# A change to a kernel

A Trainium2 kernel in raw Bass. Each change is traced through the code before it is run; then its result is given, and at the end why.

## The inputs

From the reference program:

~~~python
kernel_name = 'mk_adj_ffn_d1_adj_r2_c61a5a'
~~~

The reference program's inputs, by name, type and shape:

~~~text
x: float32 [8, 1024, 128]
adj: int32 [8, 1024, 1024]
L0_gnn_W: float32 [128, 128]
L0_gnn_a: float32 [1, 256]
L0_ffn_Wr: float32 [128, 8]
L0_ffn_br: float32 [8]
L0_ffn_W1: float32 [8, 128, 128]
L0_ffn_b1: float32 [8, 128]
L0_ffn_g1: float32 [8, 128]
L0_ffn_be1: float32 [8, 128]
L0_ffn_m1: float32 [8, 128]
L0_ffn_v1: float32 [8, 128]
L0_ffn_W2: float32 [8, 128, 128]
L0_ffn_b2: float32 [8, 128]
L0_ffn_g2: float32 [8, 128]
L0_ffn_be2: float32 [8, 128]
L0_ffn_m2: float32 [8, 128]
L0_ffn_v2: float32 [8, 128]
L0_ffn_Wo: float32 [8, 128, 128]
L0_ffn_bo: float32 [8, 128]
~~~

## The kernel

This version passes the check below. Parts that the changes do not touch are left out, as marked.

~~~python
from contextlib import ExitStack
import concourse.bass as bass
from concourse import mybir
P = 128
F32 = mybir.dt.float32
F32R = mybir.dt.float32r
BF16 = mybir.dt.bfloat16
I32 = mybir.dt.int32
ALU = mybir.AluOpType
ACT = mybir.ActivationFunctionType
AX_X = mybir.AxisListType.X
LN_EPS = 1e-5
BN_EPS = 1e-3
SLOPE = 0.2
MASKED = 1e30
LAG = 3
def gat_moe(nc, x, adj, gnn_W, gnn_a, Wr, br, W1, b1, g1, be1, m1, v1, W2, b2, g2, be2, m2, v2, Wo, bo, out):
    B, N, D = x.shape
    E, _, H = W1.shape
    U = N // P
    NT = N // P
    assert B == 8 and U == 8 and E == 8 and D == P and H == P
    TOK = B * P
    HALF = TOK // 2
# ... lines 25 to 27 left out
    with ctx:
        def sb(name, shape, dt=F32):
            return ctx.enter_context(nc.sbuf_tensor(name, shape, dt))
        def sem(name):
            return ctx.enter_context(nc.semaphore(name))
        ident = sb("ident", [P, P])
        minus_half = sb("minus_half", [P, 2 * E])
        big = sb("big", [P, 1])
        neg_r = sb("neg_r", [P, B, N])
        neg_r02 = sb("neg_r02", [P, B, N])
        neg_l08 = sb("neg_l08", [P, B * U])
        h_all = sb("h_all", [P, B, NT, D])
        adj_t = sb("adj_t", [P, 2, N], I32)
        x_t = sb("x_t", [P, 4, D])
        mask = sb("mask", [P, N], BF16)
        score = sb("score", [P, N])
        probs = sb("probs", [P, N])
        probsT = sb("probsT", [P, NT, P])
        row_min = sb("row_min", [P, 2])
        row_sum = sb("row_sum", [P, 2])
        row_rcp = sb("row_rcp", [P, 2])
        x1 = sb("x1", [P, 3 * TOK])
        stats = sb("stats", [P, 6])
        pro_stats = sb("pro_stats", [P, NT, 6])
        pro_mv = sb("pro_mv", [P, 2, NT, 2])
        pro_var = sb("pro_var", [P, 2, NT])
        pro_rstd = sb("pro_rstd", [P, NT])
        mean_var = sb("mean_var", [P, B, 2])
        var_eps = sb("var_eps", [P, B])
        rstd = sb("rstd", [P, B])
        xn_y = sb("xn_y", [P, TOK])
        xT_hi = sb("xT_hi", [P, TOK], F32R)
        xT_lo = sb("xT_lo", [P, TOK], F32R)
        hidden = sb("hidden", [P, 2, TOK])
        a1, a2 = hidden[:, 0], hidden[:, 1]
        a1_hi = sb("a1_hi", [P, TOK], F32R)
        a1_lo = sb("a1_lo", [P, TOK], F32R)
        a2_hi = sb("a2_hi", [P, TOK], F32R)
        a2_lo = sb("a2_lo", [P, TOK], F32R)
# ... lines 67 to 69 left out
        W2_hi = sb("W2_hi", [P, E * H], F32R)
        W2_lo = sb("W2_lo", [P, E * H], F32R)
# ... lines 72 to 97 left out
        yc_T = sb("yc_T", [P, P])
        pro_x = hidden
        pro_xn = xn_y
        pro_xnT = x1[:, TOK:2 * TOK]
        s2_b = xn_y[:]
        W1_raw = x1[:, 2 * TOK:3 * TOK]
        Wo_raw = h_all[:, B - 1]
        W2_raw = route_b[:].rearrange("p e h -> p (e h)")
        bank = ctx.enter_context(nc.psum_tensor("bank", [P, 8, 512], F32))
        za = bank[:, 0:2, :].rearrange("p a n -> p (a n)")
        zb = bank[:, 2:4, :].rearrange("p a n -> p (a n)")
        yb = bank[:, 4:6, :].rearrange("p a n -> p (a n)")
# ... lines 110 to 112 left out
        adj_loaded = [sem(f"adj_loaded{i}") for i in range(2)]
# ... lines 114 to 119 left out
        consts = sem("consts")
# ... lines 121 to 130 left out
        s2_ready = sem("s2_ready")
        W1_hi_ready = sem("W1_hi_ready")
        W2_scaled = sem("W2_scaled")
        W2_hi_ready = sem("W2_hi_ready")
        Wo_hi_ready = sem("Wo_hi_ready")
        W1_lo_ready = sem("W1_lo_ready")
        W2_lo_ready = sem("W2_lo_ready")
        Wo_lo_ready = sem("Wo_lo_ready")
        yc_psum = sem("yc_psum")
        yc_ready = sem("yc_ready")
        pst = sem("pst")
        pag = sem("pag")
        pve = sem("pve")
        prs = sem("prs")
        pxn = sem("pxn")
        pT = sem("pT")
        pTc = sem("pTc")
        ph = sem("ph")
        phc = sem("phc")
        pl = sem("pl")
        pr = sem("pr")
        prc = sem("prc")
        pr02 = sem("pr02")
        mask_ready = sem("mask_ready")
        e_ready = sem("e_ready")
        score_ready = sem("score_ready")
# ... lines 157 to 165 left out
        rstd_ready = sem("rstd_ready")
        xn_ready = sem("xn_ready")
# ... lines 168 to 185 left out
        yc2_ready = sem("yc2_ready")
        y_ready = sem("y_ready")
# ... lines 188 to 195 left out
        hi2_ready = sem("hi2_ready")
        lo2_ready = sem("lo2_ready")
        z3_done = sem("z3_done")
        def runs(first, last, v):
            return not isinstance(v, int) or first <= v <= last
        def turn(u, s, lag):
            return (u - 1, s - lag) if s >= lag else (u - 2, s - lag + E)
        def early(u, s):
            return isinstance(u, int) and u == 1 and s < LAG
        def await_turns(eng, semaphore, value):
            if not isinstance(value, int) or value > 0:
                eng.wait_ge(semaphore, value)
        def over_groups(eng, body, last):
            body(1)
            with eng.Fori(2, U) as u:
                body(u)
            for u in range(U, last + 1):
                body(u)
        block = ctx.enter_context(nc.Block())
        @block.sync
        def _(sp):
            def load_tile(u, s, wait):
                n = 8 * u + s
                if wait:
                    sp.wait_ge(mask_ready, n - 1)
                sp.dma_start(adj_t[:, s % 2, :], adj[s, bass.ds(u * P, P), :]).then_inc(adj_loaded[s % 2], 16)
                if not isinstance(n, int) or n >= 4:
                    sp.wait_ge(x1_ready, n - 3)
                sp.dma_start(x_t[:, s % 4, :], x[s, bass.ds(u * P, P), :]).then_inc(xt_loaded[s % 4], 16)
            def load_batch(b):
                if b >= 2:
                    sp.wait_ge(pxn, b - 1)
                sp.dma_start(pro_x[:, b % 2, :].rearrange("p (t d) -> p t d", d=D), x_tiles[b]).then_inc(
                    prox_loaded[b % 2], 16)
            load_batch(0)
            sp.sem_inc(stored, 16)
            sp.dma_start(W_sb[:], gnn_W).then_inc(gnn_loaded, 16)
            sp.dma_start(a_cols[:], gnn_a.rearrange("o (c p) -> p (o c)", c=2), allow_slow_non_contiguous=True).then_inc(gnn_loaded, 16)
            load_batch(1)
            for s in range(2):
                load_tile(0, s, False)
            sp.wait_ge(rows_clear, 1)
            for i, v in enumerate((v1, v2, g1, g2, b1, b2, m1, m2, be1, be2)):
                sp.dma_start(prm_rows[i * E:(i + 1) * E, :], v).then_inc(prm_loaded, 16)
            sp.dma_start(W1_raw.rearrange("p (e h) -> p e h", e=E), W1.rearrange("e d h -> d e h")).then_inc(w_loaded, 16)
            sp.dma_start(route_b[:], W2.rearrange("e d h -> d e h")).then_inc(w_loaded, 16)
            sp.dma_start(Wo_raw, Wo.rearrange("e h d -> h e d")).then_inc(w_loaded, 16)
            sp.dma_start(Wr_sb[:], Wr).then_inc(w_loaded, 16)
            sp.dma_start(br_b[:], br.partition_broadcast(P)).then_inc(w_loaded, 16)
            sp.dma_start(bo_sb[:], bo).then_inc(w_loaded, 16)
            for b in range(2, B):
                load_batch(b)
                load_tile(0, b, True)
            def store(g):
                sp.wait_ge(out_ready, g + 1)
                slot = x1[:, bass.ds((g % 3) * TOK, TOK)].rearrange("p (b d) -> p b d", b=B)
                sp.dma_start(out_groups[g] if isinstance(g, int) else
                             out_groups[bass.ds(g, 1)].rearrange("t p b d -> (t p) b d"), slot).then_inc(stored, 16)
            for s in range(8):
                load_tile(1, s, True)
            with sp.Fori(2, U) as u:
                for s in range(8):
                    load_tile(u, s, True)
                store(u - 2)
            store(U - 2)
            store(U - 1)
            sp.wait_ge(stored, 16 * (U + 1))
        @block.gpsimd
        def _(pool):
            nc.gpsimd.memset(ident[:], 0.0).then_inc(consts, 1)
            nc.gpsimd.memset(minus_half[:], -0.5).then_inc(consts, 1)
            nc.gpsimd.memset(big[:], MASKED).then_inc(consts, 1)
            nc.gpsimd.memset(prm_rows[:], 0.0).then_inc(rows_clear, 1)
            nc.gpsimd.memset(t2_diag[:], 0.0).then_inc(consts, 1)
            pool.wait_ge(consts, 4)
            nc.gpsimd.affine_select(out=ident[:], in_=ident[:], compare_op=ALU.not_equal, fill=1.0, base=0,
                                    pattern=[[-1, P]], channel_multiplier=1).then_inc(ident_ready, 1)
            tt = nc.gpsimd.tensor_tensor
            def score_table(b):
                pool.wait_ge(prc, b + 1)
                nc.gpsimd.tensor_scalar(neg_r02[:, b], neg_r[:, b], SLOPE, 1.0, ALU.mult, ALU.mult).then_inc(pr02, 1)
            def batch_normalise(b):
                pool.wait_ge(pve, b + 1)
                if b >= 1:
                    pool.wait_ge(pxn, b)
                tt(pro_rstd[:], pro_var[:, b % 2], minus_half[:, 0:NT], ALU.pow).then_inc(prs, 1)
                pool.wait_ge(prs, b + 1)
                if b >= 1:
                    pool.wait_ge(pT, 2 * b)
                for t in range(NT):
                    last = nc.gpsimd.tensor_scalar(pro_xn[:, t * D:(t + 1) * D], pro_x[:, b % 2, t * D:(t + 1) * D],
                                                   pro_mv[:, b % 2, t, 0:1], pro_rstd[:, t:t + 1], ALU.subtract, ALU.mult)
                last.then_inc(pxn, 1)
            batch_normalise(0)
            batch_normalise(1)
            score_table(0)
            batch_normalise(2)
            score_table(1)
            pair = [prm[:, 2 * E * i:2 * E * (i + 1)] for i in range(5)]
            pool.wait_ge(prm_ready, 1)
            nc.gpsimd.tensor_scalar(bn_t[:], pair[0], BN_EPS, None, ALU.add).then_inc(bn_step, 1)
            pool.wait_ge(bn_step, 1)
            tt(bn_s[:], bn_t[:], minus_half[:], ALU.pow).then_inc(bn_step, 1)
            pool.wait_ge(bn_step, 2)
            tt(bn_s[:], bn_s[:], pair[1], ALU.mult).then_inc(bn_step, 1)
            tt(bn_t[:], pair[2], pair[3], ALU.subtract).then_inc(bn_step, 1)
            pool.wait_ge(bn_step, 4)
            tt(bn_t[:], bn_t[:], bn_s[:], ALU.mult).then_inc(bn_step, 1)
            pool.wait_ge(bn_step, 5)
            tt(bn_t[:], bn_t[:], pair[4], ALU.add).then_inc(bn_step, 1)
            pool.wait_ge(bn_step, 6)
            nc.gpsimd.tensor_scalar(neg_t2[:], bn_t[:, E:2 * E], -1.0, None, ALU.mult).then_inc(bn_step, 1)
            nc.gpsimd.tensor_copy(t2_diag[:, 0:E * E:E + 1], bn_t[:, E:2 * E]).then_inc(bn_step, 1)
            for b in range(3, B):
                batch_normalise(b)
                score_table(b - 1)
                if b == 5:
                    pool.wait_ge(Wo_hi_ready, 1)
                    tt(Wo_lo[:], Wo_raw.rearrange("p e d -> p (e d)"), Wo_hi[:].bitcast(F32), ALU.subtract).then_inc(Wo_lo_ready, 1)
                if b == 6:
                    pool.wait_ge(W1_hi_ready, 1)
                    tt(W1_lo[:], W1_raw, W1_hi[:].bitcast(F32), ALU.subtract).then_inc(W1_lo_ready, 1)
            score_table(B - 1)
            pool.wait_ge(s2_ready, 1)
            tt(W2_raw, W2_raw, s2_b, ALU.mult).then_inc(W2_scaled, 1)
            pool.wait_ge(W2_hi_ready, 1)
            tt(W2_lo[:], W2_raw, W2_hi[:].bitcast(F32), ALU.subtract).then_inc(W2_lo_ready, 1)
            def group_rstd(g):
                pool.wait_ge(var_ready, g + 1)
                await_turns(pool, xn_ready, g)
                nc.gpsimd.tensor_tensor(rstd[:], var_eps[:], minus_half[:, 0:B], ALU.pow).then_inc(rstd_ready, 1)
            def group_sum(g):
                pool.wait_ge(xn_ready, g + 1)
                await_turns(pool, meanT_psum, g)
                tt(node_sum[:], xn_y[:, 0:TOK // 2], xn_y[:, TOK // 2:TOK], ALU.add).then_inc(sum_step, 1)
                pool.wait_ge(sum_step, 3 * g + 1)
                tt(node_sum[:, 0:TOK // 4], node_sum[:, 0:TOK // 4], node_sum[:, TOK // 4:TOK // 2], ALU.add).then_inc(sum_step, 1)
                pool.wait_ge(sum_step, 3 * g + 2)
                tt(node_sum[:, 0:P], node_sum[:, 0:P], node_sum[:, P:2 * P], ALU.add).then_inc(sum_step, 1)
            def iteration(u):
                for s in range(8):
                    if s == 1 and runs(0, U - 1, u - 1):
                        group_rstd(u - 1)
                    if s == 2 and runs(0, U - 1, u - 1):
                        group_sum(u - 1)
                    ge, e = turn(u, s, LAG + 1)
                    if runs(0, U - 1, ge):
                        pool.wait_ge(hi2_ready, E * ge + e + 1)
                        tt(a2_lo[:], a2, a2_hi[:].bitcast(F32), ALU.subtract).then_inc(lo2_ready, 1)
            over_groups(pool, iteration, U + 1)
        @block.scalar
        def _(act):
            def relu1(u, s):
                g, e = turn(u, s, LAG)
                if not runs(0, U - 1, g):
                    return
                k = E * g + e
                act.wait_ge(z1_ready, k + 1)
                await_turns(act, lo1_ready, k)
                nc.scalar.activation(a1, za, ACT.Relu, bias=bn_t[:, e:e + 1], scale=bn_s[:, e:e + 1]).then_inc(a1_ready, 1)
            def hi1(u, s):
                g, e = turn(u, s, LAG)
                if not runs(0, U - 1, g):
                    return
                k = E * g + e
                act.wait_ge(a1_ready, k + 1)
                await_turns(act, z2_ready, k)
                nc.scalar.activation(a1_hi[:], a1, ACT.Copy).then_inc(hi1_ready, 1)
            def hi2(u, s):
                g, e = turn(u, s, LAG + 1)
                if not runs(0, U - 1, g):
                    return
                k = E * g + e
                act.wait_ge(a2_ready, k + 1)
                await_turns(act, z3_done, k)
                nc.scalar.activation(a2_hi[:], a2, ACT.Copy).then_inc(hi2_ready, 1)
            def copy_pT(u, s, half):
                b = (s - 1) % 8
                m = 8 * u + s - 1
                if not runs(0, 8 * U - 1, m):
                    return
                act.wait_ge(pt_psum, 2 * m + half + 1)
                if half == 0:
                    await_turns(act, o_ready, m)
                nc.scalar.activation(probsT[:, 4 * half:4 * half + 4].rearrange("p t i -> p (t i)"), ptb, ACT.Copy).then_inc(pt_copied, 1)
            def add_edges(u, s):
                if not runs(0, U - 1, u):
                    return
                n = 8 * u + s
                act.wait_ge(adj_loaded[s % 2], 16 * (4 * u + s // 2 + 1))
                await_turns(act, score_ready, n)
                nc.scalar.activation(mask[:], adj_t[:, s % 2, :], ACT.Relu, bias=big[:, 0:1], scale=-MASKED).then_inc(mask_ready, 1)
            def exponentials(u, s):
                if not runs(0, U - 1, u):
                    return
                n = 8 * u + s
                act.wait_ge(score_ready, n + 1)
                await_turns(act, pt_psum, 2 * n)
                nc.scalar.activation(probs[:], score[:], ACT.Exp, bias=row_min[:, s % 2:s % 2 + 1], scale=-1.0,
                                     accum_out=row_sum[:, s % 2:s % 2 + 1]).then_inc(p_ready, 1)
            def step(u, s):
                    n = 8 * u + s
                    g = u - 1
                    if s == LAG + 1 and runs(0, U - 1, g):
                        act.wait_ge(rb_psum, g + 1)
                        await_turns(act, a2_ready, 8 * g)
                        nc.scalar.activation(route_b[:].rearrange("p e f -> p (e f)"), zb, ACT.Copy).then_inc(rb_ready, 1)
                    copy_pT(u, s, 0)
                    if early(u, s):
                        copy_pT(u, s, 1)
                    add_edges(u, s)
                    relu1(u, s)
                    if s == LAG and runs(0, U - 1, g):
                        act.wait_ge(meanT_psum, g + 1)
                        nc.scalar.activation(meanT[:], ob[:, 0:P], ACT.Copy).then_inc(meanT_ready, 1)
                    if not early(u, s):
                        copy_pT(u, s, 1)
                    hi1(u, s)
                    if s == LAG - 1 and runs(0, U - 1, g):
                        act.wait_ge(xT_psum, g + 1)
                        nc.scalar.activation(xT_hi[:], za, ACT.Copy).then_inc(xhi_ready, 1)
                    if s == LAG and runs(0, U - 1, g):
                        act.wait_ge(loff_ready, g + 1)
                        nc.scalar.activation(route_e[:], logit_off[:], ACT.Exp, accum_out=route_sum[:]).then_inc(re_ready, 1)
                    exponentials(u, s)
                    hi2(u, s)
            for b in range(B + 1):
                if b >= 1:
                    copy_pT(0, b - 1, 0)
                for i in range(2 if b < B else 0):
                    act.wait_ge(pT, 2 * b + i + 1)
                    if b >= 1 and i == 0:
                        act.wait_ge(ph, b)
                    half = slice(i * HALF, (i + 1) * HALF)
                    nc.scalar.activation(pro_xnT[:, half], za[:, half], ACT.Copy).then_inc(pTc, 1)
                if b == B:
                    act.wait_ge(s2_psum, 1)
                    nc.scalar.activation(s2_b, za, ACT.Copy).then_inc(s2_ready, 1)
                if b >= 1:
                    if b == 1:
                        act.wait_ge(consts, 4)
                    add_edges(0, b - 1)
                    copy_pT(0, b - 1, 1)
                if b < B:
                    act.wait_ge(pl, 2 * b + 2)
                    if b == B - 1:
                        act.wait_ge(Wo_lo_ready, 1)
                    nc.scalar.activation(h_all[:, b], pro_h[:, :, 0:D], ACT.Copy).then_inc(phc, 1)
                if b == 5:
                    act.wait_ge(yc_psum, 1)
                    nc.scalar.activation(y_const[:], bank[0:E, 0, 0:D], ACT.Copy).then_inc(yc_ready, 1)
                if b >= 1:
                    exponentials(0, b - 1)
                if b < B:
                    act.wait_ge(pr, b + 1)
                    nc.scalar.activation(neg_r[:, b], za, ACT.Copy).then_inc(prc, 1)
                if b == 1:
                    act.wait_ge(prm_psum, 1)
                    nc.scalar.activation(prm[:], bank[:, 6, 0:10 * E], ACT.Copy).then_inc(prm_ready, 1)
                if b == 4:
                    act.wait_ge(w_loaded, 16 * 6)
                    nc.scalar.activation(Wo_hi[:], Wo_raw.rearrange("p e d -> p (e d)"), ACT.Copy).then_inc(Wo_hi_ready, 1)
                if b == 5:
                    nc.scalar.activation(W1_hi[:], W1_raw, ACT.Copy).then_inc(W1_hi_ready, 1)
            def iteration(u):
                for s in range(8):
                    if u is not None and not (isinstance(u, int) and u > U and s > 5):
                        step(u, s)
                    if isinstance(u, int) and u == 1 and s == 0:
                        act.wait_ge(W2_scaled, 1)
                        nc.scalar.activation(W2_hi[:], W2_raw, ACT.Copy).then_inc(W2_hi_ready, 1)
            over_groups(act, iteration, U + 1)
        @block.vector
        def _(dve):
# ... lines 470 to 474 left out
            def batch(b):
                return pro_x[:, b % 2, :].rearrange("p (t d) -> p t d", d=D)
            def batch_stats(b):
                dve.wait_ge(prox_loaded[b % 2], 16 * (b // 2 + 1))
                for t in range(NT):
                    last = v.bn_stats(pro_stats[:, t, :], batch(b)[:, t, :])
                last.then_inc(pst, 1)
                dve.wait_ge(pst, b + 1)
                if b >= 2:
                    dve.wait_ge(pxn, b - 1)
                for t in range(NT):
                    last = v.bn_aggr(pro_mv[:, b % 2, t, :], pro_stats[:, t, :])
                last.then_inc(pag, 1)
                dve.wait_ge(pag, b + 1)
                v.tensor_scalar(pro_var[:, b % 2], pro_mv[:, b % 2, :, 1], LN_EPS, None, ALU.add).then_inc(pve, 1)
            def batch_scores(b):
                dve.wait_ge(ph, b + 1)
                v.tensor_scalar(neg_r_col[:], pro_h[:, :, D + 1], -1.0, None, ALU.mult).then_inc(pl, 1)
                v.tensor_scalar(neg_l08[:, b * U:(b + 1) * U], pro_h[:, :, D], -(1.0 - SLOPE), None, ALU.mult).then_inc(pl, 1)
            def x1_tile(um, b):
                return x1[:, bass.ds((um % 3) * TOK + b * D, D)]
            def gate2(u, s):
# ... lines 497 to 500 left out
                dve.wait_ge(z2_ready, k + 1)
                await_turns(dve, lo2_ready, k)
                if e == 0:
                    dve.wait_ge(rb_ready, ge + 1)
                v.scalar_tensor_tensor(a2.rearrange("p (b f) -> p b f", b=B),
                                       zb.rearrange("p (b f) -> p b f", b=B), neg_t2[:, e:e + 1],
                                       route_b[:, e:e + 1, :].to_broadcast([P, B, P]),
                                       ALU.max, ALU.mult).then_inc(a2_ready, 1)
            def step(u, s):
                    g = u - 1
# ... lines 511 to 516 left out
                    if old:
# ... lines 518 to 522 left out
                        v.scalar_tensor_tensor(x1_tile(um, b2_), ob[:, 0:D], row_rcp[:, c:c + 1], x_t[:, b2_ % 4, :],
                                               ALU.mult, ALU.add).then_inc(x1_ready, 1)
                    if old:
                        dve.wait_ge(x1_ready, m2_ + 1)
                        await_turns(dve, mv_ready, m2_)
                        if b2_ == 0:
                            await_turns(dve, xn_ready, um)
                    if live:
                        await_turns(dve, p_ready, n)
                        v.scalar_tensor_tensor(score[:], neg_r[:, s], neg_l08[:, bass.ds(s * U + u, 1)], neg_r02[:, s],
                                               ALU.add, ALU.min).then_inc(e_ready, 1)
                    if old:
                        v.bn_stats(stats[:], x1_tile(um, b2_)).then_inc(stats_ready, 1)
                        dve.wait_ge(stats_ready, m2_ + 1)
                    if live:
                        dve.wait_ge(e_ready, n + 1)
                        dve.wait_ge(mask_ready, n + 1)
                    m = n - 1
                    if runs(0, 8 * U - 1, m):
                        dve.wait_ge(p_ready, m + 1)
                        v.reciprocal(row_rcp[:, 1 - c:2 - c], row_sum[:, 1 - c:2 - c]).then_inc(rcp_ready, 1)
                    if old:
                        v.bn_aggr(mean_var[:, b2_, :], stats[:]).then_inc(mv_ready, 1)
                    if live:
                        v.tensor_tensor_reduce(score[:], score[:], mask[:], 1.0, 3e38, ALU.add, ALU.min,
                                               row_min[:, c:c + 1]).then_inc(score_ready, 1)
                    if s == 1 and runs(0, U - 1, g):
                        dve.wait_ge(mv_ready, 8 * g + 8)
                        v.tensor_scalar(var_eps[:], mean_var[:, :, 1], LN_EPS, None, ALU.add).then_inc(var_ready, 1)
                    if s == LAG and runs(0, U - 1, g):
                        dve.wait_ge(lg_psum, g + 1)
                        await_turns(dve, loff_ready, g)
                        v.scalar_tensor_tensor(logits[:], za[:, 0:E], 1.0 / B, br_b[:], ALU.mult, ALU.add).then_inc(lg_ready, 1)
                    if s == LAG and runs(0, U - 1, g):
                        dve.wait_ge(lg_ready, g + 1)
                        v.reduce_max(logit_max[:], logits[:], AX_X).then_inc(lmax_ready, 1)
                        dve.wait_ge(lmax_ready, g + 1)
                        v.tensor_scalar(logit_off[:], logits[:], logit_max[:], None, ALU.subtract).then_inc(loff_ready, 1)
                    gate2(u, s)
                    if s == LAG and runs(0, U - 1, g):
                        dve.wait_ge(re_ready, g + 1)
                        await_turns(dve, route_ready, g)
                        v.reciprocal(route_rcp[:], route_sum[:]).then_inc(rr_ready, 1)
                        dve.wait_ge(rr_ready, g + 1)
                        v.tensor_scalar(route[:], route_e[:], route_rcp[:], None, ALU.mult).then_inc(route_ready, 1)
                    ge, e = turn(u, s, LAG)
                    if runs(0, U - 1, ge):
                        k = E * ge + e
                        dve.wait_ge(hi1_ready, k + 1)
                        v.tensor_tensor(a1_lo[:], a1, a1_hi[:].bitcast(F32), ALU.subtract).then_inc(lo1_ready, 1)
                    if s == LAG - 1 and runs(0, U - 1, g):
                        dve.wait_ge(xhi_ready, g + 1)
                        v.tensor_tensor(xT_lo[:], za, xT_hi[:].bitcast(F32), ALU.subtract).then_inc(xlo_ready, 1)
                    if s == LAG + 2 and runs(0, U - 1, u - 2):
                        dve.wait_ge(yT_psum, u - 1)
                        slot = x1[:, bass.ds(((u - 2) % 3) * TOK, TOK)]
                        v.tensor_tensor(slot, slot, za, ALU.add).then_inc(out_ready, 1)
                    if s == LAG + 3 and runs(0, U - 1, g):
                        dve.wait_ge(rT_psum, g + 1)
                        v.tensor_copy(routeT[:], za[0:E, 0:P]).then_inc(rT_ready, 1)
                    if s == LAG + 4 and runs(0, U - 1, g):
                        dve.wait_ge(yc2_psum, g + 1)
                        await_turns(dve, y_ready, g)
                        v.tensor_copy(yc_T[:], za[:, 0:P]).then_inc(yc2_ready, 1)
                    if s == LAG - 2 and runs(0, U - 1, g):
                        dve.wait_ge(rstd_ready, g + 1)
                        for b in range(B):
                            last = v.tensor_scalar(xn_y[:, b * D:(b + 1) * D], x1_tile(g, b), mean_var[:, b, 0:1],
                                                   rstd[:, b:b + 1], ALU.subtract, ALU.mult)
                        last.then_inc(xn_ready, 1)
                    if s == LAG + 1 and runs(0, U - 1, u - 2):
                        dve.wait_ge(z3_done, 8 * (u - 1))
                        dve.wait_ge(yc2_ready, u - 1)
                        v.tensor_tensor(xn_y[:].rearrange("p (b f) -> p b f", b=B), yb.rearrange("p (b f) -> p b f", b=B),
                                        yc_T[:].unsqueeze(1).to_broadcast([P, B, P]), ALU.add).then_inc(y_ready, 1)
            batch_stats(0)
            batch_stats(1)
            for b in range(B + 1):
                if b >= 1:
                    dve.wait_ge(pr02, b)
                    step(0, b - 1)
                if b < B:
                    batch_scores(b)
                if b + 2 < B:
                    batch_stats(b + 2)
            dve.wait_ge(pxn, B)
            def iteration(u):
                for s in range(8):
                    if not (isinstance(u, int) and u > U and s > 5):
                        step(u, s)
            over_groups(dve, iteration, U + 1)
        @block.tensor
        def _(pe):
# ... lines 616 to 620 left out
            def three(z, w_hi, w_lo, a_hi, a_lo, clear=True, close=True):
                for w, a, first, final in ((w_hi, a_hi, clear, False), (w_hi, a_lo, False, False), (w_lo, a_hi, False, close)):
                    for i in range(2):
                        last = mm(z[:, i * HALF:(i + 1) * HALF], w, a[:, i * HALF:(i + 1) * HALF], start=first, stop=final)
                return last
            def transpose_group(src, done):
                for b in range(B):
                    last = nc.tensor.transpose(za[:, b * P:(b + 1) * P], src[:, b * P:(b + 1) * P], ident[:])
                last.then_inc(done, 1)
            def layer1(u, s):
                g, e = turn(u, s, LAG)
# ... lines 632 to 642 left out
                if s == 0 and runs(0, U - 1, u - 2):
                    pe.wait_ge(yc2_ready, u - 1)
                await_turns(pe, a1_ready, k)
                w = slice(e * H, (e + 1) * H)
                three(za, W1_hi[:, w], W1_lo[:, w], xT_hi[:], xT_lo[:]).then_inc(z1_ready, 1)
                return k
            def transpose_probs(u, s, half):
                m = 8 * u + s - 1
                if not runs(0, 8 * U - 1, m):
                    return
                if half == 0:
                    pe.wait_ge(p_ready, m + 1)
                await_turns(pe, pt_copied, 2 * m + half)
                for t in range(4):
                    q = 4 * half + t
                    last = nc.tensor.transpose(ptb[:, t * P:(t + 1) * P], probs[:, q * P:(q + 1) * P], ident[:])
                last.then_inc(pt_psum, 1)
            def layer3(u, s):
                g, e = turn(u, s, LAG + 2)
                if not runs(0, U - 1, g):
                    return
                k = E * g + e
                pe.wait_ge(lo2_ready, k + 1)
                if e == 0:
                    await_turns(pe, y_ready, g)
                w = slice(e * D, (e + 1) * D)
                three(yb, Wo_hi[:, w], Wo_lo[:, w], a2_hi[:], a2_lo[:], e == 0, e == E - 1).then_inc(z3_done, 1)
            def layer2(u, s):
                g, e = turn(u, s, LAG + 1)
                if not runs(0, U - 1, g):
                    return
                k = E * g + e
                pe.wait_ge(lo1_ready, k + 1)
                await_turns(pe, a2_ready, k)
                if e == 0:
                    pe.wait_ge(rb_ready, g + 1)
                w = slice(e * H, (e + 1) * H)
                three(zb, W2_hi[:, w], W2_lo[:, w], a1_hi[:], a1_lo[:]).then_inc(z2_ready, 1)
            def attend(u, s, halves=(0, 1)):
# ... lines 682 to 686 left out
                for i in halves:
# ... lines 688 to 694 left out
                    if i == 1:
                        last.then_inc(o_ready, 1)
            def step(u, s):
                    g = u - 1
                    mine = runs(0, U - 1, g)
                    transpose_probs(u, s, 0)
                    k1 = layer1(u, s)
                    if s == LAG and mine:
                        pe.wait_ge(sum_step, 3 * g + 3)
                        await_turns(pe, x1_ready, 8 * u + s - 1 if runs(0, 8 * U, 8 * u + s - 1) else 8 * U)
                        nc.tensor.transpose(ob[:, 0:P], node_sum[:, 0:P], ident[:]).then_inc(meanT_psum, 1)
                    layer2(u, s)
                    transpose_probs(u, s, 1)
                    if s >= LAG - 1 and s != LAG + 1 and k1 is not None:
                        pe.wait_ge(a1_ready, k1 + 1)
                    if s == LAG - 1 and mine:
                        pe.wait_ge(xn_ready, g + 1)
                        transpose_group(xn_y, xT_psum)
                    if s == LAG and mine:
                        pe.wait_ge(meanT_ready, g + 1)
                        mm(za[:, 0:E], meanT[:], Wr_sb[:], start=True, stop=True).then_inc(lg_psum, 1)
                    if s == LAG + 2 and runs(0, U - 1, u - 2):
                        pe.wait_ge(y_ready, u - 1)
                        transpose_group(xn_y, yT_psum)
                    if s == LAG + 3 and mine:
                        mm(za[0:E, 0:P], route[:], ident[:], start=True, stop=True).then_inc(rT_psum, 1)
                    if s == LAG + 4 and mine:
                        pe.wait_ge(rT_ready, g + 1)
                        mm(za[:, 0:P], y_const[:], routeT[:], start=True, stop=True).then_inc(yc2_psum, 1)
                    layer3(u, s)
                    attend(u, s)
                    if s == LAG and mine:
                        pe.wait_ge(route_ready, g + 1)
                        await_turns(pe, a2_ready, 8 * g)
                        for e in range(E):
                            last = nc.tensor.transpose(zb[:, e * P:(e + 1) * P], route[:, e:e + 1].to_broadcast([P, P]), ident[:])
                        last.then_inc(rb_psum, 1)
            for b in range(B + 1):
                if b >= 1:
                    if b == 2:
                        pe.wait_ge(prm_ready, 1)
                    transpose_probs(0, b - 1, 0)
                if b < B:
                    pe.wait_ge(pxn, b + 1)
                    if b == 0:
                        pe.wait_ge(WT_ready, 1)
                        pe.wait_ge(wl_ready, 1)
                    else:
                        pe.wait_ge(prc, b)
                    for t in range(NT):
                        last = nc.tensor.transpose(za[:, t * P:(t + 1) * P], pro_xn[:, t * D:(t + 1) * D], ident[:])
                        if t % 4 == 3:
                            last.then_inc(pT, 1)
                else:
                    pe.wait_ge(bn_step, 8)
                    pe.wait_ge(prc, B)
                    for e in range(E):
                        last = nc.tensor.transpose(za[:, e * P:(e + 1) * P], bn_s[:, E + e:E + e + 1].to_broadcast([P, P]), ident[:])
                    last.then_inc(s2_psum, 1)
                if b >= 1:
                    transpose_probs(0, b - 1, 1)
                if b < B:
                    if b >= 1:
                        pe.wait_ge(phc, b)
                    for t in range(NT):
                        if t % 4 == 0:
                            pe.wait_ge(pTc, 2 * b + t // 4 + 1)
                        last = mm(pro_h[:, t, 0:D + 2], pro_xnT[:, t * P:(t + 1) * P], W_aug[:, 0:D + 2], start=True, stop=True)
                    last.then_inc(ph, 1)
                if b == 5:
                    pe.wait_ge(bn_step, 8)
# ... lines 766 to 771 left out
                if b < B:
# ... lines 773 to 775 left out
                    for t in range(NT):
                        last = nc.tensor.transpose(za[:, t * P:(t + 1) * P], neg_r_col[:, t:t + 1].to_broadcast([P, P]), ident[:])
                    last.then_inc(pr, 1)
                if b >= 1:
                    attend(0, b - 1, (1,))
# ... lines 781 to 783 left out
            def iteration(u):
                for s in range(8):
                    if isinstance(u, int) and u == 1 and s == LAG:
                        pe.wait_ge(W1_lo_ready, 1)
                        pe.wait_ge(s2_ready, 1)
                    if isinstance(u, int) and u == 1 and s == LAG + 1:
                        pe.wait_ge(W2_lo_ready, 1)
                        pe.wait_ge(Wo_lo_ready, 1)
                        pe.wait_ge(yc_ready, 1)
                    if not (isinstance(u, int) and u > U and s > 5):
                        step(u, s)
            over_groups(pe, iteration, U + 1)
_INS = ["x", "adj", "L0_gnn_W", "L0_gnn_a", "L0_ffn_Wr", "L0_ffn_br", "L0_ffn_W1", "L0_ffn_b1", "L0_ffn_g1",
        "L0_ffn_be1", "L0_ffn_m1", "L0_ffn_v1", "L0_ffn_W2", "L0_ffn_b2", "L0_ffn_g2", "L0_ffn_be2", "L0_ffn_m2",
        "L0_ffn_v2", "L0_ffn_Wo", "L0_ffn_bo"]
def kernel(**inputs):
# ... lines 800 to 804 left out
    for name in _INS:
        a = np.ascontiguousarray(inputs[name])
        arrays["in_" + name] = a
        args.append(nc.dram_tensor("in_" + name, a.shape, mybir.dt.from_np(a.dtype), kind="ExternalInput").ap())
    out = nc.dram_tensor("out_0", arrays["in_x"].shape, F32, kind="ExternalOutput").ap()
# ... lines 810 to 813 left out
~~~

## The check

Each version is built for the chip and then run in the instruction-level simulator with its race detector on. The run must end, and the outputs must be finite and agree with the reference within bounds. A version can fail by a data race, a semaphore race, a deadlock, NaN or inf, wrong values, a read of memory that it has not written, or a refusal by the build. The simulator fills memory that was never written with NaN and refuses most reads of bytes that still belong to an earlier tile.

## Change 1, to the kernel above

~~~diff
--- before.py
+++ after.py
@@ -32,14 +32,13 @@
             return ctx.enter_context(nc.semaphore(name))
         ident = sb("ident", [P, P])
         minus_half = sb("minus_half", [P, 2 * E])
-        big = sb("big", [P, 1])
         neg_r = sb("neg_r", [P, B, N])
         neg_r02 = sb("neg_r02", [P, B, N])
         neg_l08 = sb("neg_l08", [P, B * U])
         h_all = sb("h_all", [P, B, NT, D])
         adj_t = sb("adj_t", [P, 2, N], I32)
         x_t = sb("x_t", [P, 4, D])
-        mask = sb("mask", [P, N], BF16)
+        mask = sb("mask", [P, 2, N], BF16)
         score = sb("score", [P, N])
         probs = sb("probs", [P, N])
         probsT = sb("probsT", [P, NT, P])
@@ -52,6 +51,7 @@
         pro_mv = sb("pro_mv", [P, 2, NT, 2])
         pro_var = sb("pro_var", [P, 2, NT])
         pro_rstd = sb("pro_rstd", [P, NT])
+        pro_shift = sb("pro_shift", [P, NT])
         mean_var = sb("mean_var", [P, B, 2])
         var_eps = sb("var_eps", [P, B])
         rstd = sb("rstd", [P, B])
@@ -142,6 +142,7 @@
         pag = sem("pag")
         pve = sem("pve")
         prs = sem("prs")
+        psh = sem("psh")
         pxn = sem("pxn")
         pT = sem("pT")
         pTc = sem("pTc")
@@ -224,7 +225,7 @@
                 sp.dma_start(x_t[:, s % 4, :], x[s, bass.ds(u * P, P), :]).then_inc(xt_loaded[s % 4], 16)
             def load_batch(b):
                 if b >= 2:
-                    sp.wait_ge(pxn, b - 1)
+                    sp.wait_ge(pxn, 2 * b - 2)
                 sp.dma_start(pro_x[:, b % 2, :].rearrange("p (t d) -> p t d", d=D), x_tiles[b]).then_inc(
                     prox_loaded[b % 2], 16)
             load_batch(0)
@@ -264,33 +265,36 @@
         def _(pool):
             nc.gpsimd.memset(ident[:], 0.0).then_inc(consts, 1)
             nc.gpsimd.memset(minus_half[:], -0.5).then_inc(consts, 1)
-            nc.gpsimd.memset(big[:], MASKED).then_inc(consts, 1)
             nc.gpsimd.memset(prm_rows[:], 0.0).then_inc(rows_clear, 1)
             nc.gpsimd.memset(t2_diag[:], 0.0).then_inc(consts, 1)
-            pool.wait_ge(consts, 4)
+            pool.wait_ge(consts, 3)
             nc.gpsimd.affine_select(out=ident[:], in_=ident[:], compare_op=ALU.not_equal, fill=1.0, base=0,
                                     pattern=[[-1, P]], channel_multiplier=1).then_inc(ident_ready, 1)
             tt = nc.gpsimd.tensor_tensor
             def score_table(b):
                 pool.wait_ge(prc, b + 1)
                 nc.gpsimd.tensor_scalar(neg_r02[:, b], neg_r[:, b], SLOPE, 1.0, ALU.mult, ALU.mult).then_inc(pr02, 1)
-            def batch_normalise(b):
+            def batch_rstd(b):
                 pool.wait_ge(pve, b + 1)
                 if b >= 1:
-                    pool.wait_ge(pxn, b)
+                    pool.wait_ge(pxn, 2 * b)
                 tt(pro_rstd[:], pro_var[:, b % 2], minus_half[:, 0:NT], ALU.pow).then_inc(prs, 1)
-                pool.wait_ge(prs, b + 1)
-                if b >= 1:
-                    pool.wait_ge(pT, 2 * b)
-                for t in range(NT):
-                    last = nc.gpsimd.tensor_scalar(pro_xn[:, t * D:(t + 1) * D], pro_x[:, b % 2, t * D:(t + 1) * D],
-                                                   pro_mv[:, b % 2, t, 0:1], pro_rstd[:, t:t + 1], ALU.subtract, ALU.mult)
-                last.then_inc(pxn, 1)
-            batch_normalise(0)
-            batch_normalise(1)
+            def await_edges(u, s):
+                if not runs(0, U - 1, u):
+                    return
+                pool.wait_ge(adj_loaded[s % 2], 16 * (4 * u + s // 2 + 1))
+                await_turns(pool, score_ready, 8 * u + s - 1)
+            def edges(u, s):
+                if runs(0, U - 1, u):
+                    nc.gpsimd.tensor_scalar(mask[:, s % 2], adj_t[:, s % 2, :], 0, MASKED, ALU.is_equal, ALU.mult).then_inc(mask_ready, 1)
+            batch_rstd(0)
+            batch_rstd(1)
+            await_edges(0, 0)
+            edges(0, 0)
             score_table(0)
-            batch_normalise(2)
-            score_table(1)
+            batch_rstd(2)
+            await_edges(0, 1)
+            edges(0, 1)
             pair = [prm[:, 2 * E * i:2 * E * (i + 1)] for i in range(5)]
             pool.wait_ge(prm_ready, 1)
             nc.gpsimd.tensor_scalar(bn_t[:], pair[0], BN_EPS, None, ALU.add).then_inc(bn_step, 1)
@@ -307,19 +311,20 @@
             nc.gpsimd.tensor_scalar(neg_t2[:], bn_t[:, E:2 * E], -1.0, None, ALU.mult).then_inc(bn_step, 1)
             nc.gpsimd.tensor_copy(t2_diag[:, 0:E * E:E + 1], bn_t[:, E:2 * E]).then_inc(bn_step, 1)
             for b in range(3, B):
-                batch_normalise(b)
-                score_table(b - 1)
+                score_table(b - 2)
+                batch_rstd(b)
+                await_edges(0, b - 1)
+                edges(0, b - 1)
                 if b == 5:
                     pool.wait_ge(Wo_hi_ready, 1)
                     tt(Wo_lo[:], Wo_raw.rearrange("p e d -> p (e d)"), Wo_hi[:].bitcast(F32), ALU.subtract).then_inc(Wo_lo_ready, 1)
                 if b == 6:
                     pool.wait_ge(W1_hi_ready, 1)
                     tt(W1_lo[:], W1_raw, W1_hi[:].bitcast(F32), ALU.subtract).then_inc(W1_lo_ready, 1)
+            score_table(B - 2)
+            await_edges(0, B - 1)
+            edges(0, B - 1)
             score_table(B - 1)
-            pool.wait_ge(s2_ready, 1)
-            tt(W2_raw, W2_raw, s2_b, ALU.mult).then_inc(W2_scaled, 1)
-            pool.wait_ge(W2_hi_ready, 1)
-            tt(W2_lo[:], W2_raw, W2_hi[:].bitcast(F32), ALU.subtract).then_inc(W2_lo_ready, 1)
             def group_rstd(g):
                 pool.wait_ge(var_ready, g + 1)
                 await_turns(pool, xn_ready, g)
@@ -334,14 +339,22 @@
                 tt(node_sum[:, 0:P], node_sum[:, 0:P], node_sum[:, P:2 * P], ALU.add).then_inc(sum_step, 1)
             def iteration(u):
                 for s in range(8):
-                    if s == 1 and runs(0, U - 1, u - 1):
-                        group_rstd(u - 1)
-                    if s == 2 and runs(0, U - 1, u - 1):
-                        group_sum(u - 1)
-                    ge, e = turn(u, s, LAG + 1)
-                    if runs(0, U - 1, ge):
+                    await_edges(u, s)
+                    ge, e = turn(u, s, LAG + 3)
+                    if runs(0, U - 1, ge) and not (isinstance(u, int) and (u > U or (u == U and s > 1))):
                         pool.wait_ge(hi2_ready, E * ge + e + 1)
                         tt(a2_lo[:], a2, a2_hi[:].bitcast(F32), ALU.subtract).then_inc(lo2_ready, 1)
+                    edges(u, s)
+                    if isinstance(u, int) and u == 1 and s == 0:
+                        pool.wait_ge(s2_ready, 1)
+                        tt(W2_raw, W2_raw, s2_b, ALU.mult).then_inc(W2_scaled, 1)
+                    if isinstance(u, int) and u == 1 and s == 1:
+                        pool.wait_ge(W2_hi_ready, 1)
+                        tt(W2_lo[:], W2_raw, W2_hi[:].bitcast(F32), ALU.subtract).then_inc(W2_lo_ready, 1)
+                    if s == 2 and runs(0, U - 1, u - 1):
+                        group_rstd(u - 1)
+                    if s == 3 and runs(0, U - 1, u - 1):
+                        group_sum(u - 1)
             over_groups(pool, iteration, U + 1)
         @block.scalar
         def _(act):
@@ -378,13 +391,6 @@
                 if half == 0:
                     await_turns(act, o_ready, m)
                 nc.scalar.activation(probsT[:, 4 * half:4 * half + 4].rearrange("p t i -> p (t i)"), ptb, ACT.Copy).then_inc(pt_copied, 1)
-            def add_edges(u, s):
-                if not runs(0, U - 1, u):
-                    return
-                n = 8 * u + s
-                act.wait_ge(adj_loaded[s % 2], 16 * (4 * u + s // 2 + 1))
-                await_turns(act, score_ready, n)
-                nc.scalar.activation(mask[:], adj_t[:, s % 2, :], ACT.Relu, bias=big[:, 0:1], scale=-MASKED).then_inc(mask_ready, 1)
             def exponentials(u, s):
                 if not runs(0, U - 1, u):
                     return
@@ -403,7 +409,6 @@
                     copy_pT(u, s, 0)
                     if early(u, s):
                         copy_pT(u, s, 1)
-                    add_edges(u, s)
                     relu1(u, s)
                     if s == LAG and runs(0, U - 1, g):
                         act.wait_ge(meanT_psum, g + 1)
@@ -419,6 +424,15 @@
                         nc.scalar.activation(route_e[:], logit_off[:], ACT.Exp, accum_out=route_sum[:]).then_inc(re_ready, 1)
                     exponentials(u, s)
                     hi2(u, s)
+            def batch_normalise(b):
+                act.wait_ge(psh, b + 1)
+                if b >= 1:
+                    act.wait_ge(pT, 2 * b)
+                for t in range(NT // 2, NT):
+                    last = nc.scalar.activation(pro_xn[:, t * D:(t + 1) * D], pro_x[:, b % 2, t * D:(t + 1) * D], ACT.Identity,
+                                                bias=pro_shift[:, t:t + 1], scale=pro_rstd[:, t:t + 1])
+                last.then_inc(pxn, 1)
+            batch_normalise(0)
             for b in range(B + 1):
                 if b >= 1:
                     copy_pT(0, b - 1, 0)
@@ -432,10 +446,9 @@
                     act.wait_ge(s2_psum, 1)
                     nc.scalar.activation(s2_b, za, ACT.Copy).then_inc(s2_ready, 1)
                 if b >= 1:
-                    if b == 1:
-                        act.wait_ge(consts, 4)
-                    add_edges(0, b - 1)
                     copy_pT(0, b - 1, 1)
+                if 1 <= b + 1 < B:
+                    batch_normalise(b + 1)
                 if b < B:
                     act.wait_ge(pl, 2 * b + 2)
                     if b == B - 1:
@@ -481,12 +494,23 @@
                 last.then_inc(pst, 1)
                 dve.wait_ge(pst, b + 1)
                 if b >= 2:
-                    dve.wait_ge(pxn, b - 1)
+                    dve.wait_ge(pxn, 2 * b - 2)
                 for t in range(NT):
                     last = v.bn_aggr(pro_mv[:, b % 2, t, :], pro_stats[:, t, :])
                 last.then_inc(pag, 1)
                 dve.wait_ge(pag, b + 1)
                 v.tensor_scalar(pro_var[:, b % 2], pro_mv[:, b % 2, :, 1], LN_EPS, None, ALU.add).then_inc(pve, 1)
+            def batch_normalise(b):
+                dve.wait_ge(prs, b + 1)
+                if b >= 1:
+                    dve.wait_ge(pxn, 2 * b)
+                v.scalar_tensor_tensor(pro_shift[:], pro_mv[:, b % 2, :, 0], -1.0, pro_rstd[:], ALU.mult, ALU.mult).then_inc(psh, 1)
+                if b >= 1:
+                    dve.wait_ge(pT, 2 * b)
+                for t in range(NT // 2):
+                    last = v.tensor_scalar(pro_xn[:, t * D:(t + 1) * D], pro_x[:, b % 2, t * D:(t + 1) * D],
+                                           pro_mv[:, b % 2, t, 0:1], pro_rstd[:, t:t + 1], ALU.subtract, ALU.mult)
+                last.then_inc(pxn, 1)
             def batch_scores(b):
                 dve.wait_ge(ph, b + 1)
                 v.tensor_scalar(neg_r_col[:], pro_h[:, :, D + 1], -1.0, None, ALU.mult).then_inc(pl, 1)
@@ -544,7 +568,7 @@
                     if old:
                         v.bn_aggr(mean_var[:, b2_, :], stats[:]).then_inc(mv_ready, 1)
                     if live:
-                        v.tensor_tensor_reduce(score[:], score[:], mask[:], 1.0, 3e38, ALU.add, ALU.min,
+                        v.tensor_tensor_reduce(score[:], score[:], mask[:, c], 1.0, 3e38, ALU.add, ALU.min,
                                                row_min[:, c:c + 1]).then_inc(score_ready, 1)
                     if s == 1 and runs(0, U - 1, g):
                         dve.wait_ge(mv_ready, 8 * g + 8)
@@ -595,17 +619,30 @@
                         dve.wait_ge(yc2_ready, u - 1)
                         v.tensor_tensor(xn_y[:].rearrange("p (b f) -> p b f", b=B), yb.rearrange("p (b f) -> p b f", b=B),
                                         yc_T[:].unsqueeze(1).to_broadcast([P, B, P]), ALU.add).then_inc(y_ready, 1)
+                    if s == LAG - 2 and runs(0, U - 1, g):
+                        dve.wait_ge(rstd_ready, g + 1)
+                        for b in range(B):
+                            last = v.tensor_scalar(xn_y[:, b * D:(b + 1) * D], x1_tile(g, b), mean_var[:, b, 0:1],
+                                                   rstd[:, b:b + 1], ALU.subtract, ALU.mult)
+                        last.then_inc(xn_ready, 1)
+                    ge, e = turn(u, s, LAG + 1)
+                    if isinstance(u, int) and u >= U and runs(0, U - 1, ge):
+                        dve.wait_ge(hi2_ready, E * ge + e + 1)
+                        v.tensor_tensor(a2_lo[:], a2, a2_hi[:].bitcast(F32), ALU.subtract).then_inc(lo2_ready, 1)
             batch_stats(0)
+            batch_normalise(0)
             batch_stats(1)
             for b in range(B + 1):
                 if b >= 1:
                     dve.wait_ge(pr02, b)
                     step(0, b - 1)
+                if b + 1 < B:
+                    batch_normalise(b + 1)
                 if b < B:
                     batch_scores(b)
                 if b + 2 < B:
                     batch_stats(b + 2)
-            dve.wait_ge(pxn, B)
+            dve.wait_ge(pxn, 2 * B)
             def iteration(u):
                 for s in range(8):
                     if not (isinstance(u, int) and u > U and s > 5):
@@ -735,7 +772,7 @@
                         pe.wait_ge(prm_ready, 1)
                     transpose_probs(0, b - 1, 0)
                 if b < B:
-                    pe.wait_ge(pxn, b + 1)
+                    pe.wait_ge(pxn, 2 * b + 2)
                     if b == 0:
                         pe.wait_ge(WT_ready, 1)
                         pe.wait_ge(wl_ready, 1)
~~~

### Trace

1. Hunks in order.
- `big` goes; `mask` becomes `[P, 2, N]`.
- `pro_shift` and semaphore `psh` are added.
- SP: `load_batch` waits `pxn` at `2 * b - 2`.
- Pool: `consts` target becomes 3. `batch_normalise` shrinks to `batch_rstd`. `await_edges`/`edges` write `mask[:, s % 2]`. The prologue is reordered. The W2 work moves into iteration 1. `a2_lo` moves to lag `LAG + 3`, with a cut at the end. `group_rstd` moves to s=2 and `group_sum` to s=3.
- ACT: `add_edges` goes; a `batch_normalise` for the upper four tiles is added.
- DVE: `pxn` target is doubled; a `batch_normalise` for the lower four tiles is added; `mask[:, c]` is read.
- DVE `step`: an `xn_y` block at `s == LAG - 2` is added at the end, and `a2_lo` for `u >= U`.
- PE: waits `pxn` at `2 * b + 2`.

2. `consts`: the remaining increments are ident, minus_half and t2_diag, so 3 equals the new target. No printed instruction still reads `big`; the ACT wait on `consts` leaves with its reader.

3. `pxn` now has two producers, DVE and ACT, one each per batch. Can a wait for `2b` be met by DVE's half of a later batch? DVE's `batch_normalise(b)` waits `prs` at `b + 1`, and `batch_rstd(b)` raises it only after `pool.wait_ge(pxn, 2 * b)`. Both halves of batch b-1 are therefore in before either half of b. For b=2: the load waits 2, which needs both halves of batch 0, the last readers of slot 0. Closed.

4. `pro_shift`: DVE writes it after `prs` (so `pro_rstd` is complete), raises `psh`, and ACT waits `psh` at `b + 1`. The rewrite for b waits `pxn` at `2 * b`, after ACT's reads of b-1. `pro_xn` is rewritten by both engines after `pT >= 2b`, when both transposing groups of the earlier batch are finished. `pro_mv` slot b%2 is rewritten after `pxn >= 2b - 2`, covering its readers. Closed.

5. Mask. For n=0 and n=1, `await_turns` waits 0 or less and is skipped. For n=2 it waits `score_ready >= 1`, so score 0, the reader of slot 0, is done. For n=17 it waits 16, so score 15, the previous reader of slot 1, is done. SP's reload of `adj_t` waits `mask_ready >= n - 1`, that is, mask n-2 done. The new operation yields 0 or 1e30 from int32, in SBUF on Pool. Closed.

6. Does the reordered prologue stall? Pool: rstd 0, rstd 1 (`pxn >= 2`), edge 0, table 0 (`prc >= 1`), rstd 2 (`pxn >= 4`), edge 1. ACT's b=0 trip does `batch_normalise(1)` before `neg_r`, and needs `psh >= 2`; DVE's b=0 trip does its own `batch_normalise(1)` first and then `batch_scores(0)`. Those feed `prc = 1`, table 0 and DVE's `step(0, 0)`. At b=3 Pool does table 1 (`prc >= 2`, ACT b=1), then rstd 3, whose `pve >= 4` comes from DVE's b=1 trip. At b=5, `Wo_hi_ready` comes from ACT's b=4 trip. At the end, table 6, edge 7 (`score_ready >= 6`) and table 7 follow. No cycle in the printed lines.

7. W2: the scaling waits `s2_ready` at Pool (1,0), ACT's copy at (1,0) waits `W2_scaled`, and PE waits `W2_lo_ready` at (1,4). The scaling reads `s2_b`, which is `xn_y`. DVE overwrites that at (1,1) only after `rstd_ready >= 1`, raised at Pool (1,2), behind a Pool instruction at (1,1) that waited for `W2_hi_ready`, itself after `W2_scaled`. Ordered.

8. `a2_lo` at lag 6: Pool's step (u,s+1) serves PE's layer3 at (u,s). Pool there needs `score_ready >= 8u + s`, which DVE supplies at step s-1, so PE's wait does not feed back on itself in printed lines. At the tail, Pool (7,7) does (6,1), (8,0) does (6,2) and (8,1) does (6,3). DVE at u=8, s=0 starts with turn lag 4: (6,4). No item is missed or doubled; the order between producers goes through `gate2`'s `await_turns(dve, lo2_ready, k)`. Part of `gate2` is left out and is not guessed at.

9. The added DVE block `if s == LAG - 2 and runs(0, U - 1, g):` ends with `last.then_inc(xn_ready, 1)`. Was the earlier one moved? The kernel already has the same block just before the `s == LAG + 1` block, and no hunk has minus lines for it. Between the mask hunk (544 to 568) and the last step hunk (595 to 619) the offset stays 24, so nothing was removed there. Both blocks run at s=1.

10. By hand, u=1, s=1, g=0. The first block waits `rstd_ready >= 1`, writes eight slices of `xn_y`, and `xn_ready` becomes 1. The `LAG + 1` block does not run at s=1. The second block's wait is already met; it writes the eight slices again, and `xn_ready` becomes 2.

11. Does any consumer wait for the second? Pool at (1,3), in `group_sum(0)`: `pool.wait_ge(xn_ready, g + 1)` is 1. It then reads all of `xn_y`. Its other gate there, `await_edges(1, 3)`, needs `score_ready >= 10`, raised by score 9, which is emitted earlier in DVE's same step. PE at (1,2): `pe.wait_ge(xn_ready, g + 1)` is also 1, before `transpose_group(xn_y, xT_psum)`. PE's preceding waits concern probabilities, with no increment after the second block named in that trip. DVE's second pass over `xn_y` is thus unordered with Pool's additions and PE's transposes. Equal values do not remove the overlap of accesses.

12. Later groups get worse. For g=1 the waits ask for 2, already met during group 0, so Pool and PE need not wait for group 1's normalisation at all. PE's (2,2) transposes and Pool's (2,3) sum can overlap both of DVE's passes or read old bytes. `xn_ready` has DVE alone as producer, in one queue, so the surplus is a wrong count rather than competing increments from different engines.

13. Weighing: the prologue, mask and lag changes close on quoted waits. The duplicated block leaves `xn_y` written by DVE after the count that releases Pool and PE, from group 0 on and on every schedule. The race detector should report that before stale data shows as wrong values; a complaint about the semaphore is the lesser alternative. Forecast: a data race on `xn_y`.

Verdict before the run: it fails with a data race (chance of passing: 4 in 100).

### Result

The version failed with a data race.

~~~text
RaceCondition: Single-core race (core 0)
WRITE(xn_y) without proper synchronization with prior op WRITE(xn_y) which is DVE instruction #259, but this WRITE is only synchronized with DVE instructions through #258.
Prior Instruction I-1630 : DVE TensorScalarPtr wait:S[rstd_ready]>=1 out=[dt.float32@xn_y_set:[[1024, 128], [1, 128]]] in=[dt.float32@x1_set:[[3072, 128], [1, 128]], dt.float32@mean_var_set:[[16, 128], [1, 1]], dt.float32@rstd_set:[[8, 128], [1, 1]]] op0=AluOpType.subtract reverse0=False op1=AluOpType.mult reverse1=False apply_transpose=False is_tensor_scalar_addr=False is_scalar_tensor_tensor=False is_tensor_tensor_scan=False negate_second_output=False 
Current Instruction I-1639 : DVE TensorScalarPtr wait:S[rstd_ready]>=1 out=[dt.float32@xn_y_set:[[1024, 128], [1, 128]]] in=[dt.float32@x1_set:[[3072, 128], [1, 128]], dt.float32@mean_var_set:[[16, 128], [1, 1]], dt.float32@rstd_set:[[8, 128], [1, 1]]] op0=AluOpType.subtract reverse0=False op1=AluOpType.mult reverse1=False apply_transpose=False is_tensor_scalar_addr=False is_scalar_tensor_tensor=False is_tensor_tensor_scan=False negate_second_output=False 
~~~

## Trying a fix

Steps 9 and 10 found this fault. I-1630 (DVE #259) and I-1639 are likely slice 0 of the earlier and the added `xn_y` block, both behind `rstd_ready` at 1; the detector named DVE's own rewrite, ordered only through #258, before step 11's readers. One block must go.

~~~diff
--- before.py
+++ after.py
@@ -609,10 +609,4 @@
                         await_turns(dve, y_ready, g)
                         v.tensor_copy(yc_T[:], za[:, 0:P]).then_inc(yc2_ready, 1)
-                    if s == LAG - 2 and runs(0, U - 1, g):
-                        dve.wait_ge(rstd_ready, g + 1)
-                        for b in range(B):
-                            last = v.tensor_scalar(xn_y[:, b * D:(b + 1) * D], x1_tile(g, b), mean_var[:, b, 0:1],
-                                                   rstd[:, b:b + 1], ALU.subtract, ALU.mult)
-                        last.then_inc(xn_ready, 1)
                     if s == LAG + 1 and runs(0, U - 1, u - 2):
                         dve.wait_ge(z3_done, 8 * (u - 1))
~~~

The added block alone remains, so `xn_ready` rises once per group and reaches `g + 1` only after the eight slices. The block between the two places runs at s=4, not s=1, so the order of DVE's work is unchanged. Pool (u,2) can raise `rstd_ready` while DVE waits at (u,1), and DVE's tail `a2_lo` stays behind the block. The main risk is a hidden fault in left-out lines. Chance of passing: 88 in 100.

The patched version passed the check.

The run confirms that deleting the earlier `xn_y` block cures the fault: one pass and one `xn_ready` increment per group remain. The patch adds no wait and gives up neither an overlap nor a part of the change, since the added block stays. No other printed place needs mending. That the message's pair is slice 0 was not shown separately, and the patched version was not run on a chip.

## Why change 1 failed

Queue order alone does not order two DVE writes of the same bytes in the check; that rule comes from the message. Before the change a single block wrote each group's `xn_y` slices and raised `xn_ready` once, so there was no second pass to order.

The reported pair writes equal bytes, and the message does not settle whether that pair alone does harm. The surplus increment could give wrong values on a chip, as step 12 traces (not run).

The trace in hindsight. Steps 9 and 10 decided the case and hold. Step 13 expected the race between DVE's write and "Pool and PE"; the reported pair is DVE against DVE, which no step tested for order. Step 3 says "`batch_rstd(b)` raises it only after `pool.wait_ge(pxn, 2 * b)`", which holds for b of 1 and more; b=0 has no earlier batch and no such wait. Step 8 rested partly on left-out lines, as it says. The patched version, which differs only by the deleted block, passed with the prologue, mask and lag changes in place, so they hold for the check. The overlaps and stale reads of steps 11 and 12 were not reported by the run, which stopped at the earlier pair.

To carry over. When a block is moved within one engine's step, check that the old copy is gone: a surviving copy rewrites its buffer without a wait on its own engine and adds a second increment to a semaphore whose waits count one per group.
